# A change to a kernel

A Trainium2 kernel in Tile for eight cores. Each change is traced through the code before it is run; then its result is given, and at the end why.

## The inputs

From the reference program:

~~~python
kernel_name = 'mk_hybrid_d1_jaxref_r4_bd9baf'
~~~

The reference program's inputs, by name, type and shape, before any split over the cores:

~~~text
L0_attn_a_inputs_q: bfloat16 [4, 2048, 256]
L0_attn_a_Wq: bfloat16 [256, 256]
L0_attn_a_bq: bfloat16 [256]
L0_attn_a_Wk: bfloat16 [256, 256]
L0_attn_a_bk: bfloat16 [256]
L0_attn_a_Wv: bfloat16 [256, 256]
L0_attn_a_bv: bfloat16 [256]
L0_attn_a_Wo: bfloat16 [256, 256]
L0_attn_a_bo: bfloat16 [256]
L0_attn_b_qw: bfloat16 [256, 256]
L0_attn_b_qb: bfloat16 [256]
L0_attn_b_kw: bfloat16 [256, 256]
L0_attn_b_vw: bfloat16 [256, 256]
L0_attn_b_vb: bfloat16 [256]
L0_attn_b_ow: bfloat16 [256, 256]
L0_attn_b_ob: bfloat16 [256]
L0_attn_b_lna_w: bfloat16 [256]
L0_attn_b_lnb_w: bfloat16 [256]
L0_attn_b_lnc_w: bfloat16 [16]
L0_attn_b_lnd_w: bfloat16 [16]
L0_attn_b_lqw: bfloat16 [16, 16]
L0_attn_b_lqb: bfloat16 [16]
L0_attn_b_lkw: bfloat16 [16, 16]
L0_attn_b_lkb: bfloat16 [16]
L0_attn_b_lvw: bfloat16 [16, 16]
L0_attn_b_lvb: bfloat16 [16]
L0_ffn_Ws1: bfloat16 [256, 128]
L0_ffn_Ws2: bfloat16 [128, 256]
L0_ffn_W1: bfloat16 [8, 256, 128]
L0_ffn_W2: bfloat16 [8, 128, 256]
L0_ffn_Wr: bfloat16 [256, 8]
~~~

## The kernel

This version passes the check below. Parts that the changes do not touch are left out, as marked.

~~~python
import numpy as np
from concourse import mybir, bass
from concourse.libnrt import PhysicalAddress, get_dma_mask_from_physical, logical_to_physical_core_id
from concourse.kernels.custom_comms.operand import DstId, remote_transfer
BF = mybir.dt.bfloat16
F32 = mybir.dt.float32
AF = mybir.ActivationFunctionType
OP = mybir.AluOpType
AX = mybir.AxisListType
ET = mybir.EngineType
LN_EPS = 1e-5
P = "L0_attn_a_"
Q = "L0_attn_b_"
R = "L0_ffn_"
def input_shard_spec():
    return {}
def consts():
    c = np.zeros((128, 816), np.float32)
    c[:, 0:128] = np.eye(128)
    for p in range(128):
        h = p // 16
        c[p, 128 + 16 * h:128 + 16 * h + 16] = 1.0
# ... lines 23 to 34 left out
def route(arm, dst_rank):
    me = arm.logical % 8
    lg = arm.logical - me + dst_rank
    ps = arm.pa.phys
    pd = logical_to_physical_core_id(lg, arm.node_id_4, trn_type="TRN2") if arm.node_id_4 is not None else None
    pa = PhysicalAddress.from_phys(pd)
    mask = get_dma_mask_from_physical(ps, pd)
    return DstId(rid=arm.pa.rid, pnc=pa.pnc), mask
LOGIT_MAX = 7.0
DIFF_SUM = 22000.0
EARLY = 2
BNS = ((0, 0), (0, 1), (2, 1), (3, 1), (4, 1))
DIRECT = ((0, 0), (0, 1))
HACT = ()
POOLQ = ()
def kernel(tc, ins, outs):
# ... lines 51 to 56 left out
    with tc.sbuf_pool(name="w", bufs=1) as wp, tc.sbuf_pool(name="wk", bufs=4) as wk, \
            tc.sbuf_pool(name="sp", bufs=1) as sp, tc.psum_pool(name="ps", bufs=1) as ps:
        def W(shape, name, dt=BF):
            return wp.tile(shape, dt, name=name)
        def S(shape, name, dt=F32):
            return sp.tile(shape, dt, name=name)
        sa = ps.tile([128, 512], F32, name="sa")
# ... lines 64 to 86 left out
        def wsrc(n):
            return ins[n][:, :].rearrange("(a p) o -> p a o", p=128)
        def row(n):
            return ins[n][:].rearrange("(a o) -> a o", a=1)
        def colv(n):
            return ins[n][:].rearrange("(p o) -> p o", o=1)
# ... lines 93 to 157 left out
        PIECES = [(0, 0, 1), (1, 0, 2), (2, 0, 2), (3, 0, 2), (0, 1, 1)]
        WID = [n * 256 for k, (c, t0, n) in enumerate(PIECES)]
# ... lines 160 to 180 left out
        def run(gens):
            live = [[s, g] for s, g in gens]
            tick = 0
            while live:
                for e in list(live):
                    if e[0] <= tick:
                        try:
                            next(e[1])
                        except StopIteration:
                            live.remove(e)
                tick += 1
        def aggr_rstd(st, n, tag):
            mv = wk.tile([128, 2, 2], F32, name="mv" + tag, tag="mv" + tag)
            rs = wk.tile([128, 2], F32, name="rs" + tag, tag="rs" + tag)
            nm = wk.tile([128, 2], F32, name="nm" + tag, tag="nm" + tag)
            for t in range(n):
                ve.bn_aggr(out=mv[:, t, :], in_=st[:, t, :])
            sc.activation(rs[:, 0:n], mv[:, 0:n, 1], AF.Ln, bias=epsc[:])
            sc.activation(rs[:, 0:n], rs[:, 0:n], AF.Exp, scale=-0.5)
            ve.scalar_tensor_tensor(out=nm[:, 0:n], in0=mv[:, 0:n, 0], scalar=-1.0, in1=rs[:, 0:n], op0=OP.mult, op1=OP.mult)
            return mv, rs, nm
# ... lines 202 to 212 left out
        def gen_early(pool):
            U = [sa[:, 0:256], sa[:, 256:512]]
# ... lines 215 to 220 left out
            wc = pool.tile([128, 2, 136], F32, name="wc", tag="kv", bufs=4)
# ... lines 222 to 227 left out
        def gen_prep(pool):
            gp.tensor_copy(out=lwr[:], in_=lw[:].unsqueeze(2).broadcast_to([16, 3, 8, 16]))
            for i, rhs in enumerate((Ct, Ct, It)):
                pe.matmul(sa[:, 16 * i:16 * i + 16], lhsT=lwr[:, i, :, :].rearrange("p a b -> p (a b)"), rhs=rhs[:, 0:16], start=True, stop=True, skip_group_check=True)
            pe.matmul(sa[:, 48:50], lhsT=It, rhs=lncr[:], start=True, stop=True, skip_group_check=True)
            yield
            for i in range(3):
                ve.tensor_tensor(out=Mw[:, i, :].rearrange("p (a b) -> p a b", a=8), in0=sa[:, 16 * i:16 * i + 16].unsqueeze(1).broadcast_to([128, 8, 16]),
                                 in1=mask3, op=OP.mult)
            ve.tensor_copy(out=lcd1[:], in_=sa[:, 48:49])
            ve.scalar_tensor_tensor(out=lcds[:], in0=sa[:, 49:50], scalar=0.25, in1=lcd1[:], op0=OP.mult, op1=OP.mult)
            yield
            for i, w in enumerate((qw, kw, vw)):
                for ih in range(2):
                    for oh in range(2):
                        pe.matmul(sa[:, ih * 256 + oh * 128:ih * 256 + oh * 128 + 128], lhsT=w[:, oh, ih * 128:ih * 128 + 128], rhs=Mw[:, i, :],
                                  start=True, stop=True, skip_group_check=True)
                yield
                sc.copy(w2[i][:].rearrange("p a b -> p (a b)"), sa[:])
                yield
            for i, rhs in enumerate((Ct, Ct, It)):
                for h in range(2):
                    gg = sa[:, 2 * i + h:2 * i + h + 1]
                    pe.matmul(gg, lhsT=rhs, rhs=lb[:, i:i + 1], start=True, stop=i == 1, skip_group_check=True)
                    if i != 1:
                        pe.matmul(gg, lhsT=Mw[:, i, :], rhs=cols[:, 2 if i == 0 else 3, h:h + 1], start=False, stop=True, skip_group_check=True)
            yield
            ve.tensor_copy(out=bcol[:].rearrange("p a b -> p (a b)"), in_=sa[:, 0:6])
            yield
            tp = pool.tile([128, 2, 256], BF, name="tp", tag="tp", offset=0)
            for oh in range(2):
                for jh in range(2):
                    pe.transpose(tp[:, jh, oh * 128:oh * 128 + 128], ow[:, oh, jh * 128:jh * 128 + 128], ident)
            yield
            ve.tensor_copy(out=owT[:], in_=tp[:])
            ve.tensor_scalar(out=bce[:], in0=bcol[:, 2, :], scalar1=evf[:], scalar2=None, op0=OP.mult)
            yield
            for jh in range(2):
                for a in range(2):
                    pe.matmul(sa[:, jh * 137:jh * 137 + 137], lhsT=ow[:, a, jh * 128:jh * 128 + 128], rhs=wsc[:, a, :], start=a == 0, stop=a == 1, skip_group_check=True)
            yield
            sc.copy(ows[:].rearrange("p a b -> p (a b)"), sa[:, 0:274])
            yield
        with tc.collective(replica_groups=[list(range(8))], shared_outs=[theirs[:], flr[:]] + [r[:] for r in rbuf], sems=7) as tcc:
            with tc.psum_pool(name="pa", bufs=1) as pa:
                warm = pa.tile([128, 512], F32, name="warm", tag="kv", bufs=4)
                for i in range(17):
                    pe.matmul(warm[:], lhsT=zz[:, 0:128], rhs=zz[:], start=True, stop=True)
                kvacc = pa.tile([128, 2, 129], F32, name="kvacc")
                lastmm = [None]
                kvmm = [None] * 4
                def genA(c):
                    st = wk.tile([128, 2, 6], F32, name="sta", tag="sta")
# ... lines 281 to 285 left out
                    xn = wk.tile([128, 2, 256], BF, name="xn", tag="xn")
# ... lines 287 to 292 left out
                    tp = pa.tile([128, 2, 256], BF, name="tp", tag="tp", bufs=2)
# ... lines 294 to 299 left out
                    kp, vp = (pa.tile([128, 2, 256], F32, name=nm_, tag="kv", bufs=4) for nm_ in ("kp", "vp"))
# ... lines 301 to 307 left out
                    e = wk.tile([128, 2, 256], BF, name="e", tag="e")
# ... lines 309 to 311 left out
                    kf = wk.tile([128, 2, 256], BF, name="kf", tag="kf")
# ... lines 313 to 320 left out
                def genQ(c):
                    qp = pa.tile([128, 2, 256], F32, name="qp", tag="kv", bufs=4)
                    for h in range(2):
                        for i in range(2):
                            pe.matmul(qp[:, h, :], lhsT=wq[:, i, h * 128:h * 128 + 128], rhs=xnT[:, c, i, :], start=i == 0, stop=False, skip_group_check=True)
                        pe.matmul(qp[:, h, :], lhsT=bq[:, h * 128:h * 128 + 128], rhs=ones[:, 0:256], start=False, stop=True, skip_group_check=True)
                    yield
                    e = wk.tile([128, 2, 256], BF, name="eq", tag="eq", bufs=2)
                    sc.activation(e[:], qp[:], AF.Exp, bias=neg1[:])
                    yield
                    ve.scalar_tensor_tensor(out=qf[:, :, c * 256:c * 256 + 256], in0=e[:], scalar=1.0, in1=qp[:], op0=OP.min, op1=OP.max)
                    yield
# ... lines 333 to 347 left out
            with tc.psum_pool(name="pb", bufs=1, reuse_waits="tile") as pb:
                def MM(shape, name, dt=F32):
                    return pb.tile(shape, dt, name=name, tag="mm", bufs=2, offset=5 * 2048)
# ... lines 351 to 354 left out
                def gen_state():
                    ve.tensor_tensor(out=kvs[:], in0=mine[:], in1=theirs[:], op=OP.add)
                    ksc = S([128, 2], "ksc")
                    ve.tensor_copy(out=ksc[:], in_=kvs[:, :, 136])
                    f = ksE[:].rearrange("p a b -> p (a b)")
                    ve.tensor_copy(out=bass.AP(f.tensor, f.offset, [list(f.ap[0]), [136 * 2, 4], [136, 2], [1, 8]]),
                                   in_=kvs[:, :, 128:136].unsqueeze(1).broadcast_to([128, 4, 2, 8]))
                    for k in range(2):
                        nr = MM([128, 128], "nr")
                        for b in range(4 * k, 4 * k + 4):
                            for h in range(2):
                                nrmm[0] = pe.matmul(nr[:], lhsT=ksE[:, 2 * (b % 4) + h, :], rhs=qf[:, h, b * 128:b * 128 + 128], start=(b % 4 == 0 and h == 0), stop=(b % 4 == 3 and h == 1))
                        if k == 0:
                            wps = MM([128, 2, 256], "wps")
                            for h in range(2):
                                pe.matmul(wps[:, h, :], lhsT=kvs[:, h, 0:128], rhs=wo[:, h, :], start=True, stop=True, skip_group_check=True)
                        yield
                        rcl = wk.tile([64, 128], F32, name="rcl", tag="rcl")
                        sc.activation(rcl[:], nr[0:64, :], AF.Ln)
                        sc.activation(rcl[:], rcl[:], AF.Exp, scale=-1.0)
                        if k == 0:
                            for h in range(2):
                                ve.scalar_tensor_tensor(out=wp2[:, h, :], in0=bvo[:, h, :], scalar=ksc[:, h:h + 1], in1=wps[:, h, :], op0=OP.mult, op1=OP.add)
                        ve.tensor_scalar(out=rc[k][0:64, :], in0=rcl[:], scalar1=1e6, scalar2=None, op0=OP.min)
                        yield
                def gen_attn(k):
                    c, t0, n = PIECES[k]
                    r = pb.tile([128, 2, 256], F32, name="xr", tag="xr", bufs=2, offset=2048)
# ... lines 383 to 391 left out
                    qh = wk.tile([128, 2, 256], BF, name="qh", tag="qh")
                    o = c * 256 + t0 * 128
                    if k in POOLQ:
                        rbs = wk.tile([128, 2, 256], BF, name="rbs", tag="rbs", bufs=2)
# ... lines 396 to 405 left out
                    xb = wk.tile([128, 2, 256], BF, name="xb", tag="xb")
# ... lines 407 to 410 left out
                def gen_ffn(k, f, xb, dst):
                    c, t0, n = PIECES[k]
                    i0 = (2 * k + f) * 2 if k < 4 else 2 * f + 1
                    tp = pb.tile([128, 2, 256], BF, name="tp", tag="tp", offset=0)
# ... lines 415 to 418 left out
                    if f == 0 and k:
                        add = wk.tile([128, 2, 256], BF, name="xbo", tag="xbo")
                        ve.tensor_tensor(out=add[:, 0:n, :], in0=xb[:, 0:n, :], in1=obb[:].unsqueeze(1).broadcast_to([128, n, 256]), op=OP.add)
                    yield
                    xT = wk.tile([128, 2, 256], BF, name="xT", tag="xT")
                    sc.copy(xT[:, :, 0:n * 128], tp[:, :, 0:n * 128])
                    bns = (k, f) in BNS
                    if bns:
                        st = wk.tile([128, 2, 6], F32, name="stf", tag="stf")
                        for t in range(n):
                            ve.bn_stats(out=st[:, t, :], in_=xb[:, t, :])
                    else:
                        xq = wk.tile([128, 2, 256], BF, name="xq", tag="xq")
# ... lines 432 to 440 left out
                    mv = wk.tile([128, 2, 2], F32, name="mvf", tag="mvf")
# ... lines 442 to 447 left out
                    rl = wk.tile([128, 256], BF, name="rl", tag="rl")
# ... lines 449 to 453 left out
                    hh = wk.tile([128, 256], BF, name="hh", tag="hh")
# ... lines 455 to 460 left out
                    y = pb.tile([128, 2, 256], F32, name="y", tag="y", bufs=2, offset=3 * 2048)
# ... lines 462 to 471 left out
                    if (k, f) not in DIRECT:
                        ys = wk.tile([128, 2, 256], BF, name="ys", tag="ys", bufs=2)
# ... lines 474 to 485 left out
                def gen_special():
# ... lines 487 to 497 left out
                    ve.tensor_scalar(out=y[:], in0=r[:], scalar1=mv[:, 0:1], scalar2=rs2[:], op0=OP.subtract, op1=OP.mult)
                    yield
                    for h in range(2):
                        pe.matmul(sa[:, 224 + 16 * h:240 + 16 * h], lhsT=y[:, h * 128:h * 128 + 128], rhs=ident[:, 0:16], start=True, stop=True, skip_group_check=True)
                    yT = [S([128, 2, 16], f"yT{j}", BF) for j in range(2)]
                    for j in range(2):
                        ve.tensor_tensor(out=yT[j][:], in0=sa[:, 224:256].rearrange("p (a b) -> p a b", a=2), in1=cols[:, j, :].unsqueeze(2).broadcast_to([128, 2, 16]), op=OP.mult)
                    yield
                    yrep = S([128, 2, 8, 16], "yrep", BF)
                    gp.tensor_copy(out=yrep[:], in_=yT[1][:].unsqueeze(2).broadcast_to([128, 2, 8, 16]))
                    qk = sa[:, 0:64].rearrange("p (a b c) -> p a b c", a=2, b=2)
                    for j in range(2):
                        for o in range(2):
                            for i in range(2):
                                pe.matmul(qk[:, j, o, :], lhsT=w2[j][:, i, o * 128:o * 128 + 128], rhs=yT[j][:, i, :], start=i == 0, stop=i == 1, skip_group_check=True)
                    qks = S([128, 2, 2, 16], "qks")
                    ve.tensor_tensor(out=qks[:], in0=qk, in1=bcol[:, 0:2, :].unsqueeze(3).broadcast_to([128, 2, 2, 16]), op=OP.add)
                    yield
                    def headrstd(src, n, tag):
                        sq = S([128, n], "sq" + tag, BF)
                        ve.tensor_tensor(out=sq[:], in0=src, in1=src, op=OP.mult)
                        ss = sa[:, 64:64 + n]
                        pe.matmul(ss, lhsT=mask16, rhs=sq[:], start=True, stop=True, skip_group_check=True)
                        rr = S([128, n], "rr" + tag)
                        sc.activation(rr[:], ss, AF.Ln, scale=1.0 / 16, bias=epsc[:])
                        sc.activation(rr[:], rr[:], AF.Exp, scale=-0.5)
                        return rr
                    rqk = headrstd(qks[:].rearrange("p a b c -> p (a b c)"), 64, "0")
                    yield
                    vr = sa[:, 256:512]
                    for i in range(2):
                        pe.matmul(vr, lhsT=yrep[:, i, :, :].rearrange("p a b -> p (a b)"), rhs=w2[2][:, i, :], start=i == 0, stop=i == 1, skip_group_check=True)
                    qp = qks[:, 0, :, :]
                    kn = S([128, 2, 16], "kn", BF)
                    ve.scalar_tensor_tensor(out=kn[:], in0=rqk[:, 32:64].rearrange("p (a b) -> p a b", a=2), scalar=lcds[:], in1=qks[:, 1, :, :], op0=OP.mult, op1=OP.mult)
                    rq, q1 = rqk[:, 0:32], qp
                    VBD = S([128, 2, 128], "VBD", BF)
                    it0 = None
                    for it in range(2):
                        if it == 1:
                            ml = sa[:, 128:160]
                            pe.matmul(ml, lhsT=Mw[:, 0, :], rhs=it0[:].rearrange("p a b -> p (a b)"), start=True, stop=True, skip_group_check=True)
                            q1t = S([128, 2, 16], "q1")
                            q1 = q1t[:]
                            ve.tensor_tensor(out=q1, in0=ml.rearrange("p (a b) -> p a b", a=2), in1=qp, op=OP.add)
                            yield
                            rq = headrstd(q1t[:].rearrange("p a b -> p (a b)"), 32, "1")[:]
                            yield
                        qn = S([128, 2, 16], f"qn{it}", BF)
                        ve.tensor_tensor(out=qn[:], in0=rq.rearrange("p (a b) -> p a b", a=2), in1=q1, op=OP.mult)
                        QBD = S([128, 2, 8, 16], f"QBD{it}", BF)
                        ve.tensor_tensor(out=QBD[:], in0=qn[:].unsqueeze(2).broadcast_to([128, 2, 8, 16]), in1=mask3.unsqueeze(1).broadcast_to([128, 2, 8, 16]), op=OP.mult)
                        yield
                        lg = sa[:, 160:192].rearrange("p (a b) -> p a b", a=2)
                        for h in range(2):
                            pe.matmul(lg[:, h, :], lhsT=QBD[:, h, :, :].rearrange("p a b -> p (a b)"), rhs=kn[:, h, :], start=True, stop=True, skip_group_check=True)
                        nmx = S([128, 2], f"nmx{it}")
                        ve.tensor_reduce(out=nmx[:], in_=lg, axis=AX.X, op=OP.max, negate=True)
                        yield
                        ee = S([128, 2, 16], f"ee{it}", BF)
                        sm = S([128, 2], f"sm{it}")
                        for h in range(2):
                            sc.activation(ee[:, h, :], lg[:, h, :], AF.Exp, bias=nmx[:, h:h + 1], accum_out=sm[:, h:h + 1])
                        if it == 0:
                            tpx = pb.tile([128, 2, 256], BF, name="tp", tag="tp", offset=0)
                            for h in range(2):
                                pe.transpose(tpx[:, h, 0:128], x1o[:, h * 128:h * 128 + 128], ident)
                            sc.copy(xTs[:], tpx[:, :, 0:128])
                        if it == 0:
                            ve.tensor_tensor(out=VBD[:], in0=vr.rearrange("p (a b) -> p a b", a=2), in1=mask16.unsqueeze(1).broadcast_to([128, 2, 128]), op=OP.mult)
                        yield
                        ve.reciprocal(out=sm[:], in_=sm[:])
                        pr = S([128, 2, 16], f"pr{it}", BF)
                        ve.tensor_tensor(out=pr[:], in0=ee[:], in1=sm[:].unsqueeze(2).broadcast_to([128, 2, 16]), op=OP.mult)
                        PBD = S([128, 2, 8, 16], f"PBD{it}", BF)
                        ve.tensor_tensor(out=PBD[:], in0=pr[:].unsqueeze(2).broadcast_to([128, 2, 8, 16]), in1=mask3.unsqueeze(1).broadcast_to([128, 2, 8, 16]), op=OP.mult)
                        yield
                        for h in range(2):
                            pe.matmul(sa[:, 224 + 16 * h:240 + 16 * h], lhsT=PBD[:, h, :, :].rearrange("p a b -> p (a b)"), rhs=R16, start=True, stop=True, skip_group_check=True)
                        if it == 1:
                            zs[0] = MM([128, 276], "z")
                            for h in range(2):
                                pe.matmul(zs[0][:, 0:128], lhsT=wsc[:, h, 0:128], rhs=xTs[:, h, :], start=h == 0, stop=False, skip_group_check=True)
                        pT = S([128, 2, 16], f"pT{it}", BF)
                        ve.tensor_copy(out=pT[:], in_=sa[:, 224:256].rearrange("p (a b) -> p a b", a=2))
                        yield
                        o = sa[:, 192:224].rearrange("p (a b) -> p a b", a=2)
                        for h in range(2):
                            pe.matmul(o[:, h, :], lhsT=VBD[:, h, :], rhs=pT[:, h, :], start=True, stop=True, skip_group_check=True)
                        if it == 1:
                            ve.scalar_tensor_tensor(out=itz[:, :, 0:16], in0=o, scalar=evf[:], in1=bce[:].unsqueeze(2).broadcast_to([128, 2, 16]), op0=OP.mult, op1=OP.add)
                        itn = S([128, 2, 16], f"it{it}", BF)
                        ve.tensor_tensor(out=itn[:], in0=o, in1=bcol[:, 2, :].unsqueeze(2).broadcast_to([128, 2, 16]), op=OP.add)
                        if it == 0:
                            it0 = itn
                        yield
                    dd = S([128, 2, 16], "dd")
                    ve.tensor_tensor(out=dd[:], in0=itn[:], in1=it0[:], op=OP.subtract)
                    ve.tensor_reduce(out=dsum[:], in_=dd[:].rearrange("p a b -> p (a b)"), axis=AX.X, op=OP.add, apply_absolute_value=True)
                    ddb = S([128, 1], "ddb", BF)
                    ve.tensor_tensor(out=ddb[:], in0=dsum[:], in1=evf[:], op=OP.mult)
                    sp_ddb[0] = ddb
                    yield
                def gen_tail():
                    i0 = 2
                    z, xT, x2s = zs[0], xTs, x1o
                    xo = sa[0:16, 256:512]
                    for h in range(2):
                        pe.matmul(z[:, 0:16], lhsT=ows[:, h, 0:128], rhs=itz[:, h, 0:16], start=False, stop=h == 1, skip_group_check=True)
                    for h in range(2):
                        pe.matmul(xo, lhsT=itz[:, h, 0:16], rhs=owT[:, h, :], start=h == 0, stop=h == 1, skip_group_check=True)
                    rl = wk.tile([128, 256], BF, name="rl", tag="rl")
                    sc.activation(rl[:, 0:128], z[:, 0:128], AF.Relu)
                    ve.tensor_tensor(out=x2s[0:16, :], in0=xo, in1=x2s[0:16, :], op=OP.add)
                    st = S([128, 6], "st_t")
                    ve.bn_stats(out=st[:], in_=x2s[:])
                    hh = wk.tile([128, 256], BF, name="hh", tag="hh")
                    ve.tensor_tensor(out=hh[:, 0:128], in0=rl[:, 0:128], in1=rl[:, 0:128], op=OP.mult)
                    mv = S([128, 2], "mv_t")
                    ve.bn_aggr(out=mv[:], in_=st[:])
                    ve.tensor_scalar(out=mv[:, 1:2], in0=mv[:, 1:2], scalar1=LN_EPS, scalar2=None, op0=OP.add)
                    ve.reciprocal(out=r2[:, i0:i0 + 1], in_=mv[:, 1:2])
                    y = sa[:, 0:256]
                    pe.matmul(y, lhsT=hh[:, 0:128], rhs=ws2[:], start=True, stop=True, skip_group_check=True)
                    yield
                    ve.scalar_tensor_tensor(out=fin[0][:], in0=y, scalar=r2[:, i0:i0 + 1], in1=x2s[:], op0=OP.mult, op1=OP.add)
                    yield
                    lgm = z[:, 256:265]
                    for h in range(2):
                        pe.matmul(lgm, lhsT=xT[:, h, :], rhs=wsc[:, h, 128:137], start=h == 0, stop=False, skip_group_check=True)
                    for h in range(2):
                        pe.matmul(lgm[0:16, :], lhsT=itz[:, h, 0:16], rhs=ows[:, h, 128:137], start=False, stop=h == 1, skip_group_check=True)
                    ve.tensor_reduce(out=amx[:, i0:i0 + 1], in_=lgm[:, 0:8], axis=AX.X, op=OP.max, apply_absolute_value=True)
                    pe.matmul(sa[:, 256:257], lhsT=ones[:, 0:128], rhs=sp_ddb[0][:], start=True, stop=True, skip_group_check=True)
                    ve.tensor_scalar(out=dfl[:], in0=sa[:, 256:257], scalar1=DIFF_SUM / 4, scalar2=None, op0=OP.is_ge)
                    yield
                ov = out.rearrange("(r i p) d -> p r i d", r=8, i=8)
                ov2 = out.rearrange("(r c p t) d -> c p r (t d)", r=8, c=4, t=2)
                def send(k):
                    c, t0, n = PIECES[k]
                    for arm in tc.SwitchCoreId([ET.Pool, ET.SP], n=256):
                        me = arm.logical % 8
                        if me:
                            d, mask = route(arm, 0)
                            tcc.remote_dma_fused([remote_transfer(dst_ids=[d], dma_engine_mask=mask, remote_sem=tcc.sems[k].sem,
                                                                  src=fin[k][:], dst=rbuf[k][:, me, :])])
                        else:
                            m = sum(bin(get_dma_mask_from_physical(logical_to_physical_core_id(arm.logical + s, arm.node_id_4, trn_type="TRN2"), arm.pa.phys)).count("1") for s in range(1, 8))
                            tcc.wait_inc(tcc.sems[k], m, acquire=[rbuf[k][:]])
                            fk = fin[k][:, 0:n * 256].rearrange("p (t d) -> p t d", d=256)
                            if n == 2:
                                sy.dma_start(out=ov2[c, :, 0, :], in_=fin[k][:])
                                sy.dma_start(out=ov2[c, :, 1:8, :], in_=rbuf[k][:, 1:8, :])
                            else:
                                i = t0
                                sy.dma_start(out=ov[:, 0, i, :], in_=fk[:, 0, :])
                                sy.dma_start(out=ov[:, 1:8, i, :], in_=rbuf[k][:, 1:8, 0:256])
                def send_flags():
                    mx = S([128, 1], "mx")
                    am2 = S([128, 16], "am2")
                    ve.tensor_tensor(out=am2[:], in0=amx[:], in1=amx[:], op=OP.mult)
                    ve.tensor_tensor(out=am2[:], in0=am2[:], in1=r2[:], op=OP.mult)
                    ve.tensor_reduce(out=mx[:], in_=am2[:], axis=AX.X, op=OP.max)
                    ve.scalar_tensor_tensor(out=fls[:, 0:1], in0=mx[:], scalar=LOGIT_MAX * LOGIT_MAX, in1=dfl[:], op0=OP.is_ge, op1=OP.max)
                    for arm in tc.SwitchCoreId([ET.Pool], n=256):
                        me = arm.logical % 8
                        if me:
                            d, mask = route(arm, 0)
                            tcc.remote_dma_fused([remote_transfer(dst_ids=[d], dma_engine_mask=mask, remote_sem=tcc.sems[6].sem, src=fls[:], dst=flr[:, me, :])])
                        else:
                            m = sum(bin(get_dma_mask_from_physical(logical_to_physical_core_id(arm.logical + s, arm.node_id_4, trn_type="TRN2"), arm.pa.phys)).count("1") for s in range(1, 8))
                            tcc.wait_inc(tcc.sems[6], m, acquire=[flr[:]])
                            gp.tensor_copy(out=flg[:, 0:1], in_=fls[:, 0:1])
                            gp.tensor_copy(out=flg[:, 1:8], in_=flr[:, 1:8, 0])
                def gen_chunk(k):
                    n = PIECES[k][2]
                    x2[k] = wk.tile([128, 2, 256], BF, name="x2", tag="x2", bufs=5)
                    yield from gen_attn(k)
                    if k == 0:
                        yield from gen_ffn(k, 0, xbs[k], x1s[:].unsqueeze(1))
                        g = gen_special()
                        while True:
                            with tc.high_priority():
                                if next(g, 1):
                                    break
                            yield
                    else:
                        yield from gen_ffn(k, 0, xbs[k], x2[k])
                    if k == 0:
                        yield from gen_tail()
                        return
                    yield from gen_ffn(k, 1, x2[k], fin[k][:].rearrange("p (t d) -> p t d", d=256))
                def late(g):
                    while nrmm[0] is None:
                        yield
                    while True:
                        with tc.issue_after(nrmm[0].ins):
                            if next(g, 1):
                                return
                        yield
                for g in (gen_state(), late(gen_prep(pb)), gen_chunk(0), gen_chunk(1), gen_chunk(2), gen_chunk(3), gen_chunk(4)):
                    for _ in g:
                        pass
                for k in (1, 2, 3, 4, 0):
                    send(k)
                send_flags()
        pe.matmul(sa[0:1, 0:8], lhsT=ones[:, 0:1], rhs=flg[:], start=True, stop=True, skip_group_check=True)
        ve.tensor_reduce(out=flgi[:], in_=sa[0:1, 0:8], axis=AX.X, op=OP.max)
        need = nc.values_load(flgi[:], min_val=0, max_val=128, skip_runtime_bounds_check_because="a count of at most 128 partitions")
        with tc.If(need > 0, preferred_fallthrough_block=False):
            exact(tc, ins, x, out, locals())
def exact(tc, ins, x, out, g):
    nc = tc.nc
    ve, sc, pe, gp = nc.vector, nc.scalar, nc.tensor, nc.gpsimd
    wkv, wq, wo, ws1, ws2, wr, bkv, bq, bo2, ob2, sel, ones, zz = (g[n] for n in "wkv wq wo ws1 ws2 wr bkv bq bo2 ob2 sel ones zz".split())
    epsc, neg1, e2, ident, mask16, mask3, m9, R16 = (g[n] for n in "epsc neg1 e2 ident mask16 mask3 m9 R16".split())
    w2, bcol, cols, Mw, lcds, owT = (g[n] for n in "w2 bcol cols Mw lcds owT".split())
    xd = nc.dram_tensor("exact_x", [8192, 256], F32)
    itd = nc.dram_tensor("exact_it", [3 * 512, 32], F32)
    xd, itd = xd[:, :], itd[:, :]
    with tc.sbuf_pool(name="fb", bufs=1) as fb, tc.psum_pool(name="fbp", bufs=1) as fp:
        def S(shape, name, dt=F32):
            return fb.tile(shape, dt, name="f_" + name)
        def mmt(shape, name, dt=F32):
            return fp.tile(shape, dt, name="f_" + name)
        w1e = S([128, 8, 2, 128], "w1e", BF)
        w2e = S([128, 8, 256], "w2e", BF)
        gp.dma_start(out=w1e[:].rearrange("p e a o -> p (e a) o"), in_=ins[R + "W1"][:, :, :].rearrange("e (a p) o -> p (e a) o", p=128))
        gp.dma_start(out=w2e[:], in_=ins[R + "W2"][:, :, :].rearrange("e p o -> p e o"))
        xf = S([128, 256], "xf")
        st, mv, rs = S([128, 6], "st"), S([128, 2], "mv"), S([128, 1], "rs")
        xn, xT = S([128, 256], "xn", BF), S([128, 2, 128], "xT", BF)
        tp, big, acc = mmt([128, 2, 128], "tp", BF), mmt([128, 512], "big"), mmt([128, 256], "acc")
        u, v = S([128, 512], "u", BF), S([128, 512], "v", BF)
        def transp(src):
            for h in range(2):
                pe.transpose(tp[:, h, :], src[:, h * 128:h * 128 + 128], ident)
            ve.tensor_copy(out=xT[:], in_=tp[:])
        def ln():
            ve.bn_stats(out=st[:], in_=xf[:])
            ve.bn_aggr(out=mv[:], in_=st[:])
            sc.activation(rs[:], mv[:, 1:2], AF.Ln, bias=epsc[:])
            sc.activation(rs[:], rs[:], AF.Exp, scale=-0.5)
            ve.tensor_scalar(out=xn[:], in0=xf[:], scalar1=mv[:, 0:1], scalar2=rs[:], op0=OP.subtract, op1=OP.mult)
            transp(xn)
        def phi(dst, src):
            sc.activation(u[:, 0:256], src, AF.Exp, bias=neg1[:])
            ve.scalar_tensor_tensor(out=dst, in0=u[:, 0:256], scalar=1.0, in1=src, op0=OP.min, op1=OP.max)
        kva, kvb = S([128, 2, 136], "kva"), S([128, 2, 136], "kvb", BF)
        kf, qf, o = S([128, 256], "kf", BF), S([128, 256], "qf", BF), S([128, 256], "o", BF)
        rn = S([128, 16], "rn")
        with tc.For_i(0, 8192, 2048) as b0:
            ve.memset(kva[:], 0.0)
            with tc.For_i(0, 2048, 128) as t:
                gp.dma_start(out=xf[:], in_=x[bass.ds(b0 + t, 128), :])
                ln()
                for h in range(2):
                    pe.matmul(big[:], lhsT=xT[:, h, :], rhs=wkv[:, h, :], start=h == 0, stop=False)
                pe.matmul(big[:], lhsT=sel[:], rhs=bkv[:], start=False, stop=True)
                phi(kf[:], big[:, 0:256])
                ve.tensor_copy(out=v[:, 0:256], in_=big[:, 256:512])
                kvp = big[:, 0:272].rearrange("p (h c) -> p h c", h=2)
                for h in range(2):
                    hs = slice(h * 128, h * 128 + 128)
                    pe.matmul(kvp[:, h, 0:128], lhsT=kf[:, hs], rhs=v[:, hs], start=True, stop=True, skip_group_check=True)
                    pe.matmul(kvp[:, h, 128:136], lhsT=kf[:, hs], rhs=ones[:, 0:8], start=True, stop=True, skip_group_check=True)
                ve.tensor_tensor(out=kva[:], in0=kva[:], in1=kvp, op=OP.add)
            ve.tensor_tensor(out=kvb[:, :, 0:128], in0=kva[:, :, 0:128], in1=mask16.unsqueeze(1).broadcast_to([128, 2, 128]), op=OP.mult)
            ve.tensor_tensor(out=kvb[:, :, 128:136], in0=kva[:, :, 128:136], in1=m9[:, 0:8].unsqueeze(1).broadcast_to([128, 2, 8]), op=OP.mult)
            with tc.For_i(0, 2048, 128) as t:
                gp.dma_start(out=xf[:], in_=x[bass.ds(b0 + t, 128), :])
                ln()
                for h in range(2):
                    for i in range(2):
                        pe.matmul(big[:, h * 128:h * 128 + 128], lhsT=wq[:, i, h * 128:h * 128 + 128], rhs=xT[:, i, :], start=i == 0, stop=False, skip_group_check=True)
                    pe.matmul(big[:, h * 128:h * 128 + 128], lhsT=bq[:, h * 128:h * 128 + 128], rhs=ones[:, 0:128], start=False, stop=True, skip_group_check=True)
                phi(qf[:], big[:, 0:256])
                for h in range(2):
                    hs = slice(h * 128, h * 128 + 128)
                    pe.matmul(big[:, hs], lhsT=qf[:, hs], rhs=kvb[:, h, 0:128], start=True, stop=True, skip_group_check=True)
                    pe.matmul(big[:, 256 + 8 * h:264 + 8 * h], lhsT=qf[:, hs], rhs=kvb[:, h, 128:136], start=True, stop=True, skip_group_check=True)
                ve.tensor_scalar(out=rn[:], in0=big[:, 256:272], scalar1=1e-6, scalar2=None, op0=OP.max)
                ve.reciprocal(out=rn[:], in_=rn[:])
                ve.tensor_tensor(out=o[:].rearrange("p (a b) -> p a b", a=16), in0=big[:, 0:256].rearrange("p (a b) -> p a b", a=16),
                                 in1=rn[:].unsqueeze(2).broadcast_to([128, 16, 16]), op=OP.mult)
                transp(o)
                for h in range(2):
                    pe.matmul(acc[:], lhsT=xT[:, h, :], rhs=wo[:, h, :], start=h == 0, stop=False)
                pe.matmul(acc[:], lhsT=sel[:], rhs=bo2[:, 0:256], start=False, stop=True)
                ve.tensor_tensor(out=xf[:], in0=xf[:], in1=acc[:], op=OP.add)
                gp.dma_start(out=xd[bass.ds(b0 + t, 128), :], in_=xf[:])
        lgt, top, gate, s1 = S([128, 8], "lgt"), S([128, 8], "top"), S([128, 8], "gate"), S([128, 1], "s1")
        def ffn():
            ln()
            for h in range(2):
                pe.matmul(big[:, 0:8], lhsT=xT[:, h, :], rhs=wr[:, h, :], start=h == 0, stop=h == 1)
            ve.tensor_copy(out=lgt[:], in_=big[:, 0:8])
            ve.max(out=top[:], in_=lgt[:])
            ve.tensor_tensor(out=s1[:], in0=top[:, 1:2], in1=top[:, 0:1], op=OP.subtract)
            sc.activation(s1[:], s1[:], AF.Exp)
            ve.tensor_scalar(out=s1[:], in0=s1[:], scalar1=1.0, scalar2=None, op0=OP.add)
            ve.tensor_scalar(out=s1[:], in0=s1[:], scalar1=1.0, scalar2=None, op0=OP.is_le)
            ve.tensor_scalar(out=gate[:], in0=lgt[:], scalar1=top[:, 0:1], scalar2=s1[:], op0=OP.is_ge, op1=OP.mult)
            for e in range(9):
                for h in range(2):
                    pe.matmul(big[:, 0:128], lhsT=ws1[:, h, :] if e == 8 else w1e[:, e, h, :], rhs=xT[:, h, :], start=h == 0, stop=h == 1)
                sc.activation(u[:, 0:128], big[:, 0:128], AF.Relu)
                ve.tensor_tensor(out=v[:, 0:128], in0=u[:, 0:128], in1=u[:, 0:128], op=OP.mult)
                pe.matmul(acc[:], lhsT=v[:, 0:128], rhs=ws2[:] if e == 8 else w2e[:, e, :], start=True, stop=True)
                ve.scalar_tensor_tensor(out=xf[:], in0=acc[:], scalar=1.0 if e == 8 else gate[:, e:e + 1], in1=xf[:], op0=OP.mult, op1=OP.add)
        its = S([128, 3, 32], "its")
        dacc = S([128, 1], "dacc")
        qks, sqb, rr = S([128, 64], "qks"), S([128, 64], "sqb", BF), S([128, 64], "rr")
        y, yT = S([128, 256], "y", BF), S([128, 2, 2, 16], "yT", BF)
        yrep, kn, qn = S([128, 2, 8, 16], "yrep", BF), S([128, 2, 16], "kn", BF), S([128, 2, 16], "qn", BF)
        BD, VBD, q1 = S([128, 2, 8, 16], "BD", BF), S([128, 2, 128], "VBD", BF), S([128, 32], "q1")
        nmx, sm, ee, pT, psb, dif = S([128, 2], "nmx"), S([128, 2], "sm"), S([128, 32], "ee"), S([128, 32], "pT", BF), S([128, 32], "psb", BF), S([128, 32], "dif")
        def v2(ap):
            return ap.rearrange("p (a b) -> p a b", a=2)
        def headrstd(src, n):
            ve.tensor_tensor(out=sqb[:, 0:n], in0=src, in1=src, op=OP.mult)
            pe.matmul(acc[:, 0:n], lhsT=mask16, rhs=sqb[:, 0:n], start=True, stop=True)
            sc.activation(rr[:, 0:n], acc[:, 0:n], AF.Ln, scale=1.0 / 16, bias=epsc[:])
            sc.activation(rr[:, 0:n], rr[:, 0:n], AF.Exp, scale=-0.5)
        def blockdiag(src):
            ve.tensor_tensor(out=BD[:], in0=v2(src).unsqueeze(2).broadcast_to([128, 2, 8, 16]), in1=mask3.unsqueeze(1).broadcast_to([128, 2, 8, 16]), op=OP.mult)
        onef = S([128, 128], "onef")
        ve.memset(onef[:], 1.0 / 2097152)
        lim, brk = S([128, 1], "lim"), S([128, 1], "brk")
        itz = S([128, 2, 128], "itz", BF)
        ve.memset(itz[:], 0.0)
        itn, obm = S([128, 32], "itn"), S([128, 256], "obm")
        ve.memset(obm[:], 0.0)
        with tc.For_i(0, 2):
            with tc.For_i(0, 8192, 128) as t:
                gp.dma_start(out=xf[:], in_=xd[bass.ds(t, 128), :])
                ve.tensor_tensor(out=xf[:], in0=xf[:], in1=obm[:], op=OP.add)
                ffn()
                ve.tensor_copy(out=o[:], in_=xf[:])
                gp.dma_start(out=xd[bass.ds(t, 128), :], in_=xf[:])
                gp.dma_start(out=out[bass.ds(t, 128), :], in_=o[:])
            ve.memset(dacc[:], 0.0)
            pe.matmul(acc[:], lhsT=sel[:], rhs=ob2[:], start=True, stop=True)
            ve.tensor_copy(out=obm[:], in_=acc[:])
            with tc.For_i(0, 4) as b:
                gp.dma_start(out=xf[:], in_=xd[bass.ds(b * 2048, 128), :])
                ve.bn_stats(out=st[:], in_=xf[:])
                ve.bn_aggr(out=mv[:], in_=st[:])
                sc.activation(rs[:], mv[:, 1:2], AF.Ln, scale=1.0 + LN_EPS, bias=e2[:])
                sc.activation(rs[:], rs[:], AF.Exp, scale=-0.5)
                ve.tensor_scalar(out=y[:], in0=xf[:], scalar1=mv[:, 0:1], scalar2=rs[:], op0=OP.subtract, op1=OP.mult)
                transp(y)
                for j in range(2):
                    ve.tensor_tensor(out=yT[:, j, :, :], in0=xT[:, :, 0:16], in1=cols[:, j, :].unsqueeze(2).broadcast_to([128, 2, 16]), op=OP.mult)
                ve.tensor_copy(out=yrep[:], in_=yT[:, 1, :, :].unsqueeze(2).broadcast_to([128, 2, 8, 16]))
                for j in range(2):
                    for h in range(2):
                        for i in range(2):
                            pe.matmul(big[:, 32 * j + 16 * h:32 * j + 16 * h + 16], lhsT=w2[j][:, i, h * 128:h * 128 + 128], rhs=yT[:, j, i, :], start=i == 0, stop=i == 1, skip_group_check=True)
                ve.tensor_tensor(out=qks[:].rearrange("p (a b) -> p a b", a=4), in0=big[:, 0:64].rearrange("p (a b) -> p a b", a=4),
                                 in1=bcol[:, 0:2, :].rearrange("p a b -> p (a b)").unsqueeze(2).broadcast_to([128, 4, 16]), op=OP.add)
                headrstd(qks[:], 64)
                ve.scalar_tensor_tensor(out=kn[:], in0=v2(rr[:, 32:64]), scalar=lcds[:], in1=v2(qks[:, 32:64]), op0=OP.mult, op1=OP.mult)
                for i in range(2):
                    pe.matmul(acc[:], lhsT=yrep[:, i, :, :].rearrange("p a b -> p (a b)"), rhs=w2[2][:, i, :], start=i == 0, stop=i == 1)
                ve.tensor_tensor(out=VBD[:], in0=v2(acc[:]), in1=mask16.unsqueeze(1).broadcast_to([128, 2, 128]), op=OP.mult)
                ve.tensor_copy(out=q1[:], in_=qks[:, 0:32])
                ve.memset(itn[:], 0.0)
                with tc.For_i(0, 3) as it:
                    ve.tensor_copy(out=psb[:], in_=itn[:])
                    pe.matmul(acc[:, 0:32], lhsT=Mw[:, 0, :], rhs=psb[:], start=True, stop=True)
                    ve.tensor_tensor(out=q1[:], in0=acc[:, 0:32], in1=q1[:], op=OP.add)
                    headrstd(q1[:], 32)
                    ve.tensor_tensor(out=qn[:], in0=v2(rr[:, 0:32]), in1=v2(q1[:]), op=OP.mult)
                    blockdiag(qn[:].rearrange("p a b -> p (a b)"))
                    for h in range(2):
                        pe.matmul(big[:, 16 * h:16 * h + 16], lhsT=BD[:, h, :, :].rearrange("p a b -> p (a b)"), rhs=kn[:, h, :], start=True, stop=True, skip_group_check=True)
                    ve.tensor_reduce(out=nmx[:], in_=v2(big[:, 0:32]), axis=AX.X, op=OP.max, negate=True)
                    for h in range(2):
                        sc.activation(ee[:, 16 * h:16 * h + 16], big[:, 16 * h:16 * h + 16], AF.Exp, bias=nmx[:, h:h + 1], accum_out=sm[:, h:h + 1])
                    ve.reciprocal(out=sm[:], in_=sm[:])
                    ve.tensor_tensor(out=v2(psb[:]), in0=v2(ee[:]), in1=sm[:].unsqueeze(2).broadcast_to([128, 2, 16]), op=OP.mult)
                    blockdiag(psb[:])
                    for h in range(2):
                        pe.matmul(big[:, 16 * h:16 * h + 16], lhsT=BD[:, h, :, :].rearrange("p a b -> p (a b)"), rhs=R16, start=True, stop=True, skip_group_check=True)
                    ve.tensor_copy(out=pT[:], in_=big[:, 0:32])
                    for h in range(2):
                        pe.matmul(big[:, 16 * h:16 * h + 16], lhsT=VBD[:, h, :], rhs=pT[:, 16 * h:16 * h + 16], start=True, stop=True, skip_group_check=True)
                    ve.tensor_tensor(out=v2(itn[:]), in0=v2(big[:, 0:32]), in1=bcol[:, 2, :].unsqueeze(2).broadcast_to([128, 2, 16]), op=OP.add)
                    gp.dma_start(out=itd[bass.ds(it * 512 + b * 128, 128), :], in_=itn[:])
                for i in range(2):
                    gp.dma_start(out=its[:, i, :], in_=itd[bass.ds(b * 128 + i * 512, 128), :])
                ve.tensor_tensor(out=dif[:], in0=its[:, 1, :], in1=its[:, 0, :], op=OP.subtract)
                ve.tensor_reduce(out=s1[:], in_=dif[:], axis=AX.X, op=OP.add, apply_absolute_value=True)
                ve.tensor_tensor(out=dacc[:], in0=dacc[:], in1=s1[:], op=OP.add)
            pe.matmul(acc[:, 0:1], lhsT=onef[:], rhs=dacc[:], start=True, stop=True)
            ve.tensor_scalar(out=lim[:], in0=acc[:, 0:1], scalar1=0.1, scalar2=0.01, op0=OP.mult, op1=OP.add)
            ve.tensor_tensor(out=brk[:], in0=acc[:, 0:1], in1=lim[:], op=OP.is_lt)
            with tc.For_i(0, 4) as b:
                for i in range(1, 3):
                    gp.dma_start(out=its[:, i, :], in_=itd[bass.ds(b * 128 + i * 512, 128), :])
# ... lines 899 to 906 left out
~~~

## The check

Each version is built for the chip and then run in the instruction-level simulator with its race detector on. The run must end, and the outputs must be finite and agree with the reference within bounds. A version can fail by a data race, a semaphore race, a deadlock, NaN or inf, wrong values, a read of memory that it has not written, or a refusal by the build. The simulator fills memory that was never written with NaN and refuses most reads of bytes that still belong to an earlier tile. Tile gives a tile its slot at its first write; tiles of one tag take their slots in the order in which the code first writes them, while other ready work may be reordered; a deadlock over slots is found when the kernel is built.

## Change 1, to the kernel above

~~~diff
--- before.py
+++ after.py
@@ -695,7 +695,7 @@
                             if next(g, 1):
                                 return
                         yield
-                for g in (gen_state(), late(gen_prep(pb)), gen_chunk(0), gen_chunk(1), gen_chunk(2), gen_chunk(3), gen_chunk(4)):
+                for g in (gen_state(), gen_chunk(0), gen_chunk(1), late(gen_prep(pb)), gen_chunk(2), gen_chunk(3), gen_chunk(4)):
                     for _ in g:
                         pass
                 for k in (1, 2, 3, 4, 0):
~~~

### Trace

1. The diff has one hunk, in the tuple that drives the generators.
 - Before: `gen_state(), late(gen_prep(pb)), gen_chunk(0), gen_chunk(1), ...`. After: `gen_state(), gen_chunk(0), gen_chunk(1), late(gen_prep(pb)), gen_chunk(2), ...`.
 - No operand, shape, pool or semaphore is edited. The trace order moves for `gen_prep`'s accesses to `sa`, `lwr`, `Mw`, `lcd1`, `lcds`, `w2`, `bcol`, `owT`, `bce`, `ows` and a `tp` tile of `pb` at offset 0.

2. How the loop drives the generators. `for _ in g: pass` exhausts each one before the next begins, so nothing interleaves in code order. Trip 0 is all of `gen_state`, trip 1 all of `gen_chunk(0)`, trip 2 all of `gen_chunk(1)`, trip 3 `late(gen_prep(pb))`, the last `gen_chunk(4)`. Previously prep was trip 1 and chunk 0 was trip 2.

3. Can `late` spin? It yields while `nrmm[0] is None`. `gen_state` sets it at `nrmm[0] = pe.matmul(nr[:], ...)` in both trips of its k loop, and it still runs first. So `issue_after(nrmm[0].ins)` has an instruction, and the wait ends at the first check.

4. What does `gen_chunk(0)` run? With k == 0 it goes through `gen_attn(0)`, `gen_ffn(0, 0, ...)`, then `gen_special()` to its end, then `gen_tail()`, and returns. So all of special and tail now comes before any line of prep. Parts of `gen_attn`, `gen_ffn` and the start of `gen_special` are left out; the printed part of special suffices for the next steps.

5. Who writes `w2` before its first printed read? Special's first trip, j=0, o=0, i=0: `pe.matmul(qk[:, j, o, :], lhsT=w2[j][:, i, o * 128:o * 128 + 128], rhs=yT[j][:, i, :], ...)`. The printed writer in the main kernel is prep's `sc.copy(w2[i][:].rearrange("p a b -> p (a b)"), sa[:])`, three trips, one per q, k and v. All three are now traced two generators later. Tile derives a read-after-write edge from accesses already traced; the later copy can only be held behind this matmul as a write-after-read. No semaphore can therefore bring the folded weights here before the read. The middle case `w2[1]` and the last case `w2[2]` in the `vr` matmul stand the same way.

6. Could an earlier left-out line fill `w2`? The printed left-out ranges include tile setup, whose contents are not known. Prep, however, computes the value from `qw`, `kw`, `vw` and `Mw` and is the place that gives `w2` its meaning; a hidden initial fill would leave wrong folded weights, not the needed ones. No printed line closes the suspicion.

7. The remaining prep outputs, taken in order of use:
 - `bcol[:, 0:2, :]` is read in the `qks` add; its printed writer is `ve.tensor_copy(out=bcol[:]..., in_=sa[:, 0:6])` in prep.
 - `lcds[:]` is the scalar for `kn`; it is written by prep's `scalar_tensor_tensor`.
 - `Mw[:, 0, :]` is read at it == 1; it is written by prep's `tensor_tensor` with `mask3`.
 - `bce[:]` is read for `itz` at it == 1, and in the tail `ows` and `owT` feed the `z` and `xo` matmuls. All three have prep as printed writer.
 All of them are read ahead of their writers in the same way.

8. Does the move disturb `sa`? Prep's scratch writes to columns 0 to 511 now come after special and tail. Those consumers, such as `fin[0][:]` from `y = sa[:, 0:256]` and `dfl` from `sa[:, 256:257]`, are traced earlier, so prep's matmuls wait for those reads by Tile's dependencies. The last reuse, `pe.matmul(sa[0:1, 0:8], ...)`, starts with `start=True`. This place closes.

9. Does the `tp` tag break? Its tiles are first written in code order: chunk 0's FFN, special's `tpx`, chunk 1's, then prep's. Each earlier one has its consumer traced before the next write, for example `sc.copy(xTs[:], tpx[:, :, 0:128])`, so no slot cycle appears from the printed lines.

10. Weighing. The fault of steps 5 and 7 holds on every schedule: special consumes weights and constants whose producing instructions come later. `w2[0]` is the earliest such printed read. Since Tile gives a slot at the first write, that read meets a tile with no slot or unwritten bytes; the simulator fills these with NaN, so NaN propagation is the nearest alternative, with a builder stop over the slot behind it. The forecast is a read of memory that was never written.

Verdict before the run: it reads memory that it has not written, or goes out of bounds (chance of passing: 2 in 100).

### Result

The version read memory that it had not written, or went out of bounds.

~~~text
concourse.bass_interp.WorkerFailure: Worker process crashed during simulation: 1 (exit code 1), 2 (exit code 1), 5 (exit code 1), 6 (exit code 1), 7 (exit code 1), 8 (exit code 1)
Worker 1 raised RuntimeError: Attempt to read data for sbuf tensor w20_231 (id: 71) accessed memory that's uninitialized
(The other workers' errors are in this exception's `raised`, and on stderr.)
~~~

## Trying a fix

Step 5 of the trace found it: w20_231 in the message of worker 1 is w2[0], read by the special's qk matmul inside gen_chunk(0) before gen_prep's sc.copy is traced. Step 7's bcol, lcds, Mw, bce, ows and owT share the slip. Only chunk 0 must follow prep; chunk 1 may stay ahead.

~~~diff
--- before.py
+++ after.py
@@ -696,5 +696,5 @@
                                 return
                         yield
-                for g in (gen_state(), gen_chunk(0), gen_chunk(1), late(gen_prep(pb)), gen_chunk(2), gen_chunk(3), gen_chunk(4)):
+                for g in (gen_state(), gen_chunk(1), late(gen_prep(pb)), gen_chunk(0), gen_chunk(2), gen_chunk(3), gen_chunk(4)):
                     for _ in g:
                         pass
~~~

Prep is again traced before special and tail, so every folded weight has its writer ahead of its reader, while prep still stands behind chunk 1. Tile counts and sizes are unchanged, and sends follow all chunks. The new risk is chunk 1 running before chunk 0: a left-out line could make it read something that chunk 0 or prep writes, or the new order on tags tp, xr and mm could block a slot. No printed line shows either. Chance of passing: 86 in 100.

The patched version passed the check.

The pass confirms that prep traced before chunk 0 is enough, and that chunk 1 can run ahead of both; the patched version was not run on a chip. The patch cures the fault: every printed reader of prep's outputs again follows its writer. It gives up the part of the change that put chunk 0 ahead of prep, and it also puts chunk 1 ahead of chunk 0, which neither the kernel nor the change did. Prep could also be driven inside `gen_chunk(0)`, just before `gen_special()`, which no run tested.

## Why change 1 failed

Tile derives dependencies from accesses already traced, so a writer traced after its reader can only wait behind it. The rule is Tile's trace order, applied to the printed loop, which exhausts each generator before the next. Before the change, `late(gen_prep(pb))` stood ahead of `gen_chunk(0)`, the one chunk that enters `gen_special` and `gen_tail`, and that protected these reads.

A chip would be harmed: the matmul would take whatever bytes that SBUF tile held. The code settles this; whether the flag would then send the run to `exact` is not run.

The trace in hindsight. Step 5 decided it, and step 7 holds for the other outputs of prep.

Step 6 rested on left-out setup lines when it asked about a hidden fill. The message settles that doubt: at least part of the tile read was unwritten. The line that creates `w2` is left out, so that `w20_231` is `w2[0]` is read from its name. Step 10 left NaN and a builder stop open; the build went through and the simulator refused the read before any NaN was reported.

Steps 8 and 9 found no fault in `sa` or the `tp` tag. The patched version also runs prep after a chunk and passes, though with chunk 0 behind prep, so the exact order of step 9 was not run to its end.

To carry over. When generators that are exhausted one after another are reordered, list every tile that the moved generator writes and check that each reader that needs those values, including those inside nested generators such as `gen_special`, is still traced after the write; Tile orders accesses as traced and cannot bring a later write forward.
